# A change to a kernel

A Trainium2 kernel in raw Bass. Each change is traced through the code before it is run; then its result is given, and at the end why.

## The inputs

From the reference program:

~~~python
kernel_name = 'mk_xattn_ffn_d2_seqx_r4_07a3d7'
~~~

The reference program's inputs, by name, type and shape:

~~~text
x: float32 [4, 1024, 256]
ctx_1024: float32 [4, 154, 256]
mask_BxSxS2_ik1: int32 [4, 1024, 154]
mask_Bx1xSxS2_ff0: float32 [4, 1, 1024, 154]
L0_xattn_w_q: float32 [256, 256]
L0_xattn_b_q: float32 [256]
L0_xattn_w_k: float32 [256, 256]
L0_xattn_b_k: float32 [256]
L0_xattn_w_v: float32 [256, 256]
L0_xattn_b_v: float32 [256]
L0_xattn_w_o: float32 [256, 256]
L0_xattn_b_o: float32 [256]
L0_ffn_Wg: float32 [8, 256]
L0_ffn_W1: float32 [8, 512, 256]
L0_ffn_W2: float32 [8, 512, 256]
L0_ffn_W3: float32 [8, 256, 512]
L1_xattn_wo_w: float32 [256, 256]
L1_xattn_wo_b: float32 [256]
L1_ffn_w_gate: float32 [704, 256]
L1_ffn_w_up: float32 [704, 256]
L1_ffn_w_down: float32 [256, 704]
~~~

## The kernel

This version passes the check below. Parts that the changes do not touch are left out, as marked.

~~~python
from contextlib import ExitStack, contextmanager
import numpy as np
import concourse.bass as bass
from concourse import mybir
F32, F32R, BF16, I32, U32 = (mybir.dt.float32, mybir.dt.float32r, mybir.dt.bfloat16, mybir.dt.int32,
                             mybir.dt.uint32)
ALU = mybir.AluOpType
ACT = mybir.ActivationFunctionType
AX = mybir.AxisListType
P = 128
LOG_P = 7
B, S, D = 4, 1024, 256
SK = 154
H, DK = 16, 16
TOK = B * S
NT = TOK // P
BLK = 512
NB = TOK // BLK
TPB = BLK // P
KC = D // P
# ... lines 21 to 33 left out
def layer_norm(nc, sb, sem, stats, tag):
# ... lines 35 to 39 left out
    def vector(e):
        e.tensor_tensor(total[:], stats[:, :, 1], stats[:, :, 4], ALU.add).then_inc(moments, 1)
        e.tensor_tensor(gap[:], stats[:, :, 1], stats[:, :, 4], ALU.subtract).then_inc(moments, 1)
        e.tensor_tensor(spread[:], stats[:, :, 2], stats[:, :, 5], ALU.add).then_inc(moments, 1)
# ... lines 44 to 68 left out
def wait_apart(e, sem, value):
    if not isinstance(value, int):
        value = e.to_reg(value)
        e.wait_ge(sem, 1)
    e.wait_ge(sem, value)
@contextmanager
def stage_semaphores(nc, prefix):
    used = []
    def sem(name):
        used.append(nc.alloc_semaphore(name=prefix + name))
        return used[-1]
    yield sem
    nc.clear_and_free_semaphores(used)
    nc.all_engine_barrier()
def constants(nc, ident, ident_b):
    with ExitStack() as ctx:
        sem = ctx.enter_context(stage_semaphores(nc, "id_"))
        zeroed, drawn = sem("zeroed"), sem("drawn")
        block = ctx.enter_context(nc.Block())
        @block.gpsimd
        def _(e):
            e.memset(ident[:], 0.0).then_inc(zeroed, 1)
            e.wait_ge(zeroed, 1)
            e.affine_select(out=ident[:], in_=ident[:], compare_op=ALU.not_equal, fill=1.0, base=0,
                            pattern=[[-1, P]], channel_multiplier=1).then_inc(drawn, 1)
            e.wait_ge(drawn, 1)
            e.tensor_copy(ident_b[:], ident[:]).then_inc(drawn, 1)
# ... lines 96 to 105 left out
def normalise_block(e, X, xn, rstd, shift, n, k, xn_ready):
    for t in range(TPB):
        T = n * TPB + t
        e.activation(xn[:, k, t, :], X[:, T, :], ACT.Identity, bias=shift[:, bass.ds(T, 1)],
                     scale=rstd[:, bass.ds(T, 1)]).then_inc(xn_ready, 1)
# ... lines 111 to 115 left out
def prepare_keys(nc, X, stats, fw, x, ctxT, wkT, bk, wvT, bv, key_parts, v_dram):
    with ExitStack() as ctx:
        def sb(name, shape, dt=F32):
            return ctx.enter_context(nc.sbuf_tensor("pk_" + name, shape, dt))
        sem = ctx.enter_context(stage_semaphores(nc, "pk_"))
# ... lines 121 to 128 left out
        w_loaded, stored = sem("w_loaded"), sem("stored")
# ... lines 130 to 132 left out
        x_stats, fw_zeroed = sem("x_stats"), sem("fw_zeroed")
        block = ctx.enter_context(nc.Block())
        @block.gpsimd
        def _(e):
            e.memset(fw[:], 0.0).then_inc(fw_zeroed, 1)
            e.wait_ge(fw_zeroed, 1)
        @block.sync
        def _(e):
            e.dma_start(cT[:], ctxT.rearrange("(c p) t -> p c t", p=P)).then_inc(w_loaded, 16)
            e.dma_start(wk[:], wkT.rearrange("(c p) t -> p c t", p=P)).then_inc(w_loaded, 16)
            e.dma_start(wv[:], wvT.rearrange("(c p) t -> p c t", p=P)).then_inc(w_loaded, 16)
            e.dma_start(bks[:], bk).then_inc(w_loaded, 16)
            e.dma_start(bvs[:], bv.partition_broadcast(P)).then_inc(w_loaded, 16)
            for q in range(4):
                e.dma_start(X[:, q * 8:q * 8 + 8, :], x[q * 8:q * 8 + 8].rearrange("n p d -> p n d")
                            ).then_inc(x_loaded[q], 16)
            for l, steps in ((1, 4), (0, 8)):
                e.wait_ge(cut, steps)
                for i in range(3):
                    e.dma_start(key_parts[l, i].rearrange("(c p) t -> p c t", p=P), parts[l][:, i, :, :]
                                ).then_inc(stored, 16)
            e.wait_ge(v_taken, 2 * B)
            for b in range(B):
                e.dma_start(v_dram[b, 0:KM, :], vm[:, b, :]).then_inc(stored, 16)
                e.dma_start(v_dram[b, KM:SK, :], vr[:, b, :]).then_inc(stored, 16)
            e.wait_ge(stored, 16 * (6 + 2 * B))
        @block.tensor
        def _(e):
            e.wait_ge(w_loaded, 80)
            for m in range(KC):
                for a in range(2):
                    for c in range(KC):
                        mm = e.matmul(ps[:, 2 * m + a, 0:half], wk[:, c, m * P:(m + 1) * P],
                                      cT[:, c, a * half:(a + 1) * half], start=(c == 0), stop=(c == KC - 1))
                    mm.then_inc(k_ready, 1)
            for b in range(B):
                if b >= 2:
                    e.wait_ge(v_taken, 2 * (b - 1))
                for r, (lo, n) in enumerate(((0, KM), (KM, KR))):
                    for c in range(KC):
                        mm = e.matmul(ps[0:n, 4 + 2 * (b % 2) + r, 0:D], cT[:, c, b * SK + lo:b * SK + lo + n],
                                      wv[:, c, :], start=(c == 0), stop=(c == KC - 1))
                    mm.then_inc(v_ready, 1)
        @block.vector
        def _(e):
            e.wait_ge(w_loaded, 80)
            def split(src, p, n):
                e.tensor_copy(p[:, 0], src).then_inc(cut, 1)
                e.wait_ge(cut, n + 1)
                e.tensor_tensor(rest[:], src, p[:, 0], ALU.subtract).then_inc(cut, 1)
# ... lines 183 to 185 left out
                e.tensor_tensor(p[:, 2], rest[:], p[:, 1], ALU.subtract).then_inc(cut, 1)
                e.wait_ge(cut, n + 4)
            def quarter_stats(q):
                e.wait_ge(x_loaded[q], 16)
                with e.Fori(0, NT // 16) as i:
                    for t in range(4):
                        tile_stats(e, X, stats, q * (NT // 4) + 4 * i + t).then_inc(x_stats, 1)
# ... lines 193 to 209 left out
            e.wait_ge(x_stats, NT)
def prepare_queries(nc, X, stats, ident, query_parts, wqT=None, bq=None):
    tag = "q0_" if wqT is not None else "q1_"
    with ExitStack() as ctx:
        def sb(name, shape, dt=F32):
            return ctx.enter_context(nc.sbuf_tensor(tag + name, shape, dt))
        sem = ctx.enter_context(stage_semaphores(nc, tag))
        project = wqT is not None
        rstd, shift, norm_ready, ln_vector, ln_scalar = layer_norm(nc, sb, sem, stats, "")
# ... lines 219 to 224 left out
        w_loaded, zero_bias = sem("w_loaded"), sem("zero_bias")
# ... lines 226 to 229 left out
        block = ctx.enter_context(nc.Block())
        @block.sync
        def _(e):
            if project:
                e.dma_start(wq[:], wqT.rearrange("(c p) t -> p c t", p=P)).then_inc(w_loaded, 16)
                e.dma_start(bqs[:], bq).then_inc(w_loaded, 16)
            def body(n, k, i, more):
                e.wait_ge(part2, n + 1)
                e.dma_start(query_parts.rearrange("c (m p) t -> p (c m) t", p=P)[:, :, bass.ts(n, BLK)],
                            parts[:, k].rearrange("p c m t -> p (c m) t")).then_inc(stored[k], 16)
            block_pairs(e, body)
            for k in range(2):
                e.wait_ge(stored[k], 16 * (NB // 2))
        @block.scalar
        def _(e):
            ln_scalar(e)
            e.wait_ge(norm_ready, 1)
            e.wait_ge(w_loaded if project else zero_bias, 32 if project else 1)
            def body(n, k, i, more):
                if more:
                    e.wait_ge(tp_ready, n + 1)
                    normalise_block(e, X, xn, rstd, shift, n + 2, k, xn_ready)
                e.wait_ge(src_ready, n + 1)
                if reused(n):
                    e.wait_ge(stored[k], 16 * i)
                for m in range(KC):
                    e.activation(parts[:, k, 0, m, :], src[:, k, m, :], ACT.Identity, bias=bqs[:, m:m + 1]
                                 ).then_inc(part0, 1)
            for k in range(2):
                normalise_block(e, X, xn, rstd, shift, k, k, xn_ready)
            block_pairs(e, body)
        @block.tensor
        def _(e):
            def turn(n, k):
                e.wait_ge(xn_ready, TPB * (n + 1))
                if reused(n):
                    e.wait_ge(xnT_ready if project else rest_ready, KC * (n - 1))
                transpose_block(e, tp, xn, ident, k, tp_ready)
            def body(n, k, i, more):
                if project:
                    e.wait_ge(xnT_ready, KC * (n + 1))
                    if reused(n):
                        e.wait_ge(rest_ready, KC * (n - 1))
                    for m in range(KC):
                        for c in range(KC):
                            mm = e.matmul(qp[:, k, m, :], wq[:, c, m * P:(m + 1) * P], xnT[:, k, c, :],
                                          start=(c == 0), stop=(c == KC - 1))
                    mm.then_inc(qp_ready, 1)
                if more:
                    turn(n + 2, k)
            if project:
                e.wait_ge(w_loaded, 32)
            for k in range(2):
                turn(k, k)
            block_pairs(e, body)
        @block.vector
        def _(e):
# ... lines 287 to 309 left out
            if project:
                e.wait_ge(w_loaded, 32)
# ... lines 312 to 319 left out
def attention(nc, tag, X, stats, ident, ident_b, query_parts, key_parts, v_dram, mask, maskT, woT, bo, exact_mask, relu,
# ... lines 321 to 323 left out
    with ExitStack() as ctx:
        def sb(name, shape, dt=F32):
            return ctx.enter_context(nc.sbuf_tensor(tag + name, shape, dt))
        def pb(name, shape, dt=F32):
            return ctx.enter_context(nc.psum_tensor(tag + name, shape, dt))
        sem = ctx.enter_context(stage_semaphores(nc, tag))
# ... lines 330 to 354 left out
        w_loaded, v_clear, ones_set, spread_set, k2_ones = (
            sem(s) for s in ("w_loaded", "v_clear", "ones_set", "spread_set", "k2_ones"))
# ... lines 357 to 369 left out
        x_step, x_last, x_stats = sem("x_step"), sem("x_last"), sem("x_stats")
# ... lines 371 to 382 left out
        block = ctx.enter_context(nc.Block())
        @block.sync
        def _(e):
# ... lines 386 to 413 left out
            e.dma_start(wo[:], woT.rearrange("(c p) t -> p c t", p=P)).then_inc(w_loaded, 16)
            e.dma_start(bos[:], bo.partition_broadcast(P)).then_inc(w_loaded, 16)
# ... lines 416 to 448 left out
        def _(e):
# ... lines 450 to 461 left out
            e.tensor_copy(identm[:], ident[:]).then_inc(spread_set, 1)
            for j in range(4):
                e.tensor_copy(spread_f[0:32, 32 * j:32 * j + KR], ident[0:32, 0:KR]).then_inc(spread_set, 1)
# ... lines 465 to 498 left out
            def residuals(n):
                bias = bos[:].unsqueeze(1).to_broadcast([P, TPB, D])
                steps = 2 if relu else 1
                rows = X[:, bass.ts(n - 1, TPB), :]
# ... lines 503 to 509 stand in the diff
                e.tensor_tensor(rows, o[:], rows, ALU.add).then_inc(x_ready, 1)
            convert1(0, 0, 0)
# ... lines 512 to 514 left out
            def body(b, first, last):
                if not first:
                    spread_values(b)
                for k in range(2):
# ... lines 519 to 523 left out
                    if not (first and k == 0):
# ... lines 525 to 527 left out
        def _(e):
            e.wait_ge(spread_set, 6)
            e.wait_ge(w_loaded, 32)
# ... lines 531 to 643 left out
        def _(e):
            def evacuate(n, k, g):
# ... lines 646 to 648 left out
                e.activation(CT[:, k, g, :], CX[:, g % 2, :], ACT.Copy).then_inc(ct_ready, 1)
            def context_T(T):
# ... lines 651 to 653 left out
                e.activation(cnT[:].rearrange("p c t -> p (c t)"), Y1[:, 0:D], ACT.Copy).then_inc(cnT_ready, 1)
            def take_out(n, t):
# ... lines 656 to 658 left out
                e.activation(o[:, t, :], Y1[:, D:2 * D], ACT.Copy).then_inc(o_taken, 1)
            def turned_block(b, k):
# ... lines 661 to 663 left out
                e.activation(nT[:, k, :], Y0b[0:3 * H, 0:BLK], ACT.Copy).then_inc(nT_ready, 1)
# ... lines 665 to 690 left out
        def _(e):
# ... lines 692 to 704 left out
            def cut_max(n, b, k):
# ... lines 706 to 712 left out
                e.scalar_tensor_tensor(out=r[0], in0=rmax[:, k], scalar=-1.0, in1=p[0], op0=ALU.mult,
                                       op1=ALU.subtract).then_inc(nparts_step, 1)
# ... lines 715 to 717 left out
                e.tensor_tensor(r[1], r[0], p[1], ALU.subtract).then_inc(nparts_step, 1)
# ... lines 719 to 731 left out
            def residual(T):
# ... lines 733 to 740 left out
                tile_stats(e, X, stats, T).then_inc(x_stats, 1)
# ... lines 742 to 748 left out
            e.wait_ge(w_loaded, 32)
# ... lines 750 to 753 left out
            def body(b, first, last):
                if not first:
                    copy_keys(b)
                for k in range(2):
                    n = 2 * b + k
                    ahead, behind = not (last and k == 1), not (first and k == 0)
                    for u in range(NU2):
# ... lines 761 to 768 left out
                        if u >= NU2 - TPB and not (isinstance(n, int) and n < 2):
                            e.wait_ge(x_ready, n - 1)
                            tile_stats(e, X, stats, TPB * (n - 2) + u - (NU2 - TPB)).then_inc(x_stats, 1)
            batches(e, body)
            normalise(TPB * (NB - 1))
            for t in range(TPB):
# ... lines 775 to 777 left out
                tile_stats(e, X, stats, TPB * (NB - 2) + t).then_inc(x_stats, 1)
            e.wait_ge(x_stats, NT)
FI = 704
# ... lines 781 to 795 left out
    amax, _, inv, v, m = q
# ... lines 797 to 817 left out
def fp4_weights(fw):
    return (fw[:, 0:GU].rearrange("p (a d) -> p a d", d=D),
            fw[:, GU:GU + DN].rearrange("p (a f) -> p a f", f=FI))
def load_fp4_weights(e, fw, w_gate, w_up, w_down, loaded):
    gu, dn = fp4_weights(fw)
    for s, w in enumerate((w_gate, w_up)):
        e.dma_start(gu[:, s * FIC:s * FIC + FIC - 1, :],
                    w[0:(FIC - 1) * P, :].rearrange("(f p) d -> p f d", p=P)).then_inc(loaded, 16)
        e.dma_start(gu[0:LAST, s * FIC + FIC - 1, :], w[(FIC - 1) * P:FI, :]).then_inc(loaded, 16)
    for c in range(KC):
        e.dma_start(dn[:, c, :], w_down[c * P:(c + 1) * P, :]).then_inc(loaded, 16)
NE, FE = 8, 512
FC = FE // P
TOP = 2
MB = (TOP * TOK + NE * (P - 1)) // P + 1
# ... lines 833 to 842 stand in the diff
        gate_of = outer.enter_context(nc.sbuf_tensor("m_gate_of", [P, MB], F32))
# ... lines 844 to 856 stand in the diff
        sem = ctx.enter_context(stage_semaphores(nc, "r_"))
        rstd, shift, norm_ready, ln_vector, ln_scalar = layer_norm(nc, sb, sem, stats, "")
        xn, xnT, wg = sb("xn", [P, 2, TPB, D]), sb("xnT", [P, 2, KC, BLK]), sb("wg", [P, KC, NE])
# ... lines 860 to 868 left out
        acc_v = acc_dram[0:TOK].rearrange("(t p) d -> p t d", p=P)
        xn_v = xn_dram[0:TOK].rearrange("(t p) d -> p t d", p=P)
        block = ctx.enter_context(nc.Block())
        @block.sync
        def _(e):
            e.dma_start(wg[:], wgT.rearrange("(c p) t -> p c t", p=P)).then_inc(wg_loaded, 16)
            e.wait_ge(zeroed, 1)
            e.dma_start(acc_dram[TOK:TOK + P, :], zero[:]).then_inc(stored, 16)
            e.dma_start(xn_dram[TOK:TOK + P, :], zero[:]).then_inc(stored, 16)
            def body(n, k, i, more):
# ... lines 879 to 888 stand in the diff
        @block.scalar
        def _(e):
            ln_scalar(e)
            e.wait_ge(norm_ready, 1)
            def body(n, k, i, more):
                if more:
                    e.wait_ge(tp_ready, n + 1)
                    e.wait_ge(xn_stored[k], 16 * (i + 1))
                    normalise_block(e, X, xn, rstd, shift, n + 2, k, xn_ready)
            for k in range(2):
                normalise_block(e, X, xn, rstd, shift, k, k, xn_ready)
            block_pairs(e, body)
        @block.tensor
        def _(e):
            def turn(n, k):
                e.wait_ge(xn_ready, TPB * (n + 1))
                if reused(n):
                    e.wait_ge(xnT_ready, KC * (n - 1))
                transpose_block(e, tp, xn, ident, k, tp_ready)
            def body(n, k, i, more):
                e.wait_ge(xnT_ready, KC * (n + 1))
                if reused(n):
                    e.wait_ge(index_ready, TPB * (n - 1))
                for t in range(TPB):
                    for c in range(KC):
                        mm = e.matmul(lg[:, k, t * NE:(t + 1) * NE], xnT[:, k, c, t * P:(t + 1) * P],
                                      wg[:, c, :], start=(c == 0), stop=(c == KC - 1), skip_group_check=True)
                mm.then_inc(lg_ready, 1)
                if more:
                    turn(n + 2, k)
            e.wait_ge(wg_loaded, 16)
            for k in range(2):
                turn(k, k)
            block_pairs(e, body)
        @block.vector
        def _(e):
# ... lines 925 to 930 left out
            def body(n, k, i, more):
# ... lines 932 to 934 left out
                for t in range(TPB):
                    e.max(top[:, k, t, :], lg[:, k, t * NE:(t + 1) * NE]).then_inc(best_ready, 1)
                if more:
                    context(n + 2, k)
                for t in range(TPB):
                    wait_apart(e, best_ready, n * TPB + t + 1)
                    e.max_index(top_i[:, k, t, :], top[:, k, t, :], lg[:, k, t * NE:(t + 1) * NE]
                                ).then_inc(index_ready, 1)
                e.wait_ge(index_ready, TPB * (n + 1))
                e.tensor_copy(best[:, bass.ts(n, TPB), :], top[:, k]).then_inc(kept, 1)
                e.tensor_copy(best_i[:, bass.ts(n, TPB), :], top_i[:, k]).then_inc(kept, 1)
            e.memset(zero[:], 0.0).then_inc(zeroed, 1)
            ln_vector(e)
            for k in range(2):
                context(k, k)
# ... lines 950 to 956 stand in the diff
        sem = ctx.enter_context(stage_semaphores(nc, "s_"))
        count_i, count = sb("count_i", [P, P], I32), sb("count", [P, P])
        token_i, token1 = sb("token_i", [P, NT], I32), sb("token1", [P, NT])
        empty_i, empty = sb("empty_i", [P, 1], I32), sb("empty", [P, 1])
        before, ones = sb("before", [P, P], BF16), sb("ones", [P, P], BF16)
# ... lines 962 to 965 left out
        one_hot = sb("one_hot", [P, TOP, NT, NE])
        both = sb("both", [P, NT, NE], BF16)
        total = sb("total", [P, NE, NT])
        running = sb("running", [P, NE, NT])
        n_i, n_f = sb("n_i", [P, NE], I32), sb("n_f", [P, NE])
        b_end, b_start = sb("b_end", [P, NE]), sb("b_start", [P, NE])
        place = sb("place", [P, NT, NE])
        picked = sb("picked", [P, NT, NE])
# ... lines 974 to 976 left out
        passed, passed_n = sb("passed", [P, MB, NE]), sb("passed_n", [P, MB])
        who = sb("who", [P, 2, TOP, SG, P])
        there = sb("there", [P, 2, TOP, SG, MB])
        what = sb("what", [P, 2, TOP, SG, 2, MB])
        row_f, filled = sb("row_f", [P, MB]), sb("filled", [P, MB])
# ... lines 982 to 987 stand in the diff
        block = ctx.enter_context(nc.Block())
        @block.gpsimd
        def _(e):
            e.iota(count_i[:], pattern=[[1, P]], base=0, channel_multiplier=0).then_inc(drawn, 1)
            e.iota(token_i[:], pattern=[[P, NT]], base=1, channel_multiplier=1).then_inc(drawn, 1)
            e.iota(empty_i[:], pattern=[[0, 1]], base=TOK, channel_multiplier=1).then_inc(drawn, 1)
# ... lines 994 to 999 left out
                            pattern=[[-1, P]], channel_multiplier=1).then_inc(drawn, 1)
            e.wait_ge(drawn, 5)
            e.tensor_copy(before[:], before_f[:]).then_inc(const_ready, 1)
# ... lines 1003 to 1008 stand in the diff
                        e.wait_ge(there_ready, TOP * (2 * i + k) + c + 1)
                        e.tensor_tensor(what[:, k, c, :, 1, :], there[:, k, c],
                                        gate[:, c, bass.ts(2 * i + k, SG)].unsqueeze(2).to_broadcast([P, SG, MB]),
                                        ALU.mult).then_inc(gates_ready, 1)
        @block.scalar
# ... lines 1014 to 1019 stand in the diff
            e.wait_ge(both_ready, 1)
            m = both[:].rearrange("p t e -> p (t e)")
            e.matmul(ps[:, 0, 0:NT * NE], before[:], m, start=True, stop=True)
            e.matmul(ps[:, 1, 0:NT * NE], ones[:], m, start=True, stop=True).then_inc(counts_ready, 1)
            e.matmul(ps[:, 2, 0:P], zeros[:], zeros[:], start=True, stop=False, skip_group_check=True)
            e.matmul(ps[:, 2, P:2 * MB], zeros[:], zeros[:, 0:2 * MB - P], start=False, stop=False,
                     skip_group_check=True).then_inc(hot_used, 2)
            with e.Fori(0, NT // (2 * SG)) as i:
                for k in range(2):
                    e.wait_ge(who_ready, TOP * (2 * i + k + 1))
                    e.wait_ge(token_ready, TOP * (2 * i + k + 1))
                    e.wait_ge(gates_ready, TOP * (2 * i + k + 1))
                    for t in range(SG):
                        for c in range(TOP):
                            mm = e.matmul(ps[:, 2, 0:2 * MB], who[:, k, c, t, :],
                                          what[:, k, c, t].rearrange("p a b -> p (a b)"), start=False, stop=False,
                                          skip_group_check=True)
                    mm.then_inc(hot_used, 1)
        @block.vector
        def _(e):
            steps = [0]
            def chain(ins):
                steps[0] += 1
                ins.then_inc(step, 1)
                e.wait_ge(step, steps[0])
            e.tensor_tensor(diff[:], best[:, :, 1], best[:, :, 0], ALU.subtract).then_inc(diff_ready, 1)
# ... lines 1046 to 1082 left out
            with e.Fori(0, NT // (2 * SG)) as i:
                for k in range(2):
                    e.wait_ge(hot_used, 2 * i + k + 1)
                    tiles = bass.ts(2 * i + k, SG)
                    for c in range(TOP):
                        e.tensor_tensor(there[:, k, c], block_no[:, c, tiles].unsqueeze(2).to_broadcast([P, SG, MB]),
                                        count[:, 0:MB].unsqueeze(1).to_broadcast([P, SG, MB]), ALU.is_equal
                                        ).then_inc(there_ready, 1)
                    for c in range(TOP):
# ... lines 1092 to 1095 left out
                        e.tensor_tensor(what[:, k, c, :, 0, :], there[:, k, c],
                                        token1[:, tiles].unsqueeze(2).to_broadcast([P, SG, MB]), ALU.mult
                                        ).then_inc(token_ready, 1)
            e.wait_ge(hot_used, NT // SG + 2)
            chain(e.tensor_copy(gate_of[:], ps[:, 2, MB:2 * MB]))
            chain(e.tensor_scalar(filled[:], ps[:, 2, 0:MB], 0.0, None, ALU.is_equal))
            chain(e.tensor_scalar(row_f[:], filled[:], empty[:, 0:1], -1.0, ALU.mult, ALU.add))
# ... lines 1103 to 1109 stand in the diff
            return ctx.enter_context(nc.sbuf_tensor("e_" + name, shape, dt))
        def pb(name, shape):
            return ctx.enter_context(nc.psum_tensor("e_" + name, shape, F32))
# ... lines 1113 to 1129 stand in the diff
            def run(e):
                for j in range(3):
                    body(e, j, j % 2, j // 2)
                with e.Fori(1, (MB - 4) // 2) as i:
                    body(e, 2 * i + 1, 1, i)
                    body(e, 2 * i + 2, 0, i + 1)
                for j in range(MB - 3, MB):
# ... lines 1137 to 1140 left out
        def there(j, ahead):
            return not (isinstance(j, int) and j + ahead >= MB)
        def late(j, n):
            return not (isinstance(j, int) and j < n)
        block = ctx.enter_context(nc.Block())
        @block.gpsimd
        def _(e):
# ... lines 1148 to 1154 left out
            def add(j, k):
                e.wait_ge(y_ready, j + 1)
                e.wait_ge(out_ready, j + 1)
                if late(j, 1):
                    wait_apart(e, added, 16 * j)
                e.indirect_dma_start(out=acc_dram, out_offset=bass.IndirectOffsetOnAxis(ap=row_out[:, k, :], axis=0),
                                     in_=y[:, k, :], in_offset=None, compute_op=ALU.add).then_inc(added, 16)
# ... lines 1162 to 1168 left out
            e.wait_ge(acc_stored, 16)
            blocks(body)(e)
            add(MB - 1, 1)
            e.wait_ge(added, 16 * MB)
# ... lines 1173 to 1182 stand in the diff
                e.wait_ge(gathered[k], 16 * (nth + 1))
                if late(j, 1):
                    e.wait_ge(xgT_ready, j)
                for c in range(KC):
                    mm = e.transpose(xt[:, c * P:(c + 1) * P], xg[:, k, c * P:(c + 1) * P], ident[:])
                mm.then_inc(xt_ready, 1)
            def hidden(j, k):
                x = e.value_load(expert_of[0:1, bass.ds(j, 1)], min_val=0, max_val=NE - 1)
# ... lines 1191 to 1193 left out
                for h, W in ((h1, W1), (h2, W2)):
                    for c in range(KC):
                        mm = e.matmul(h[:, k, :], xgT[:, k, c, :],
                                      W[:, bass.ds(x, 1), c, :].rearrange("p e f -> p (e f)"), start=(c == 0),
                                      stop=(c == KC - 1))
                    mm.then_inc(h_ready, 1)
# ... lines 1200 to 1218 stand in the diff
                if there(j, 1):
                    turn_x(j + 1, 1 - k, nth if k == 0 else nth + 1)
                if not is_first(j):
                    down(j - 1, 1 - k)
# ... lines 1223 to 1229 stand in the diff
        def _(e):
            def context(j, k):
                e.wait_ge(xt_ready, j + 1)
                if late(j, 2):
                    e.wait_ge(h_ready, 2 * (j - 1))
                e.activation(xgT[:, k].rearrange("p c t -> p (c t)"), xt[:, 0:D], ACT.Copy).then_inc(xgT_ready, 1)
            def body(e, j, k, nth):
                e.wait_ge(h_ready, 2 * j + 1)
                if late(j, 2):
                    e.wait_ge(hid_ready, j - 1)
                e.activation(act[:, k, :], h1[:, k, :], ACT.Silu).then_inc(act_ready, 1)
                if there(j, 1):
                    context(j + 1, 1 - k)
# ... lines 1243 to 1249 stand in the diff
        def _(e):
            def row_for_gather(j, k, nth):
# ... lines 1252 to 1257 stand in the diff
                e.tensor_copy(row_out[:, k, :], row_of[:, bass.ds(j, 1)]).then_inc(out_ready, 1)
                e.wait_ge(yp_ready, j + 1)
                e.tensor_scalar(y[:, k, :], yp[:, 0:D], gate_of[:, bass.ds(j, 1)], None, ALU.mult
                                ).then_inc(y_ready, 1)
# ... lines 1262 to 1266 left out
            def quantise_share(i, part):
                src = fw[:, bass.ts(i, WSHARE)]
# ... lines 1269 to 1278 left out
            def body(e, j, k, nth):
# ... lines 1280 to 1282 left out
                e.wait_ge(h_ready, 2 * j + 2)
                if late(j, 2):
                    e.wait_ge(ht_ready, j - 1)
# ... lines 1286 to 1291 stand in the diff
                    quantise_share(nth - 1 - (1 - k), 1 - k)
            row_for_gather(0, 0, 0)
# ... lines 1294 to 1299 stand in the diff
                    for t in range(4):
                        tile_stats(e, X, stats, q * (NT // 4) + 4 * i + t).then_inc(x_stats, 1)
            e.wait_ge(x_stats, NT)
def transpose_weights(nc, ident, fw, wgu, wd):
    with ExitStack() as ctx:
        sem = ctx.enter_context(stage_semaphores(nc, "w_"))
        gu, dn = fp4_weights(fw)
        tp = ctx.enter_context(nc.psum_tensor("w_tp", [P, 8, BLK], F32))
        tp_ready, high_ready, low_ready = sem("tp_ready"), sem("high_ready"), sem("low_ready")
# ... lines 1309 to 1319 left out
        block = ctx.enter_context(nc.Block())
        @block.tensor
        def _(e):
            for i, (src, m, n, _) in enumerate(jobs):
                if i >= 8:
                    e.wait_ge(low_ready, i - 7)
                e.transpose(tp[0:m, i % 8, 0:n], src, ident[0:src.shape[0], 0:src.shape[0]]).then_inc(tp_ready, 1)
        @block.scalar
        def _(e):
            for i, (_, m, n, out) in enumerate(jobs):
                e.wait_ge(tp_ready, i + 1)
                e.activation(out[:, 0], tp[0:m, i % 8, 0:n], ACT.Copy).then_inc(high_ready, 1)
        @block.vector
        def _(e):
            for i, (_, m, n, out) in enumerate(jobs):
                e.wait_ge(high_ready, i + 1)
                e.tensor_tensor(out[:, 1], tp[0:m, i % 8, 0:n], out[:, 0].bitcast(F32), ALU.subtract
                                ).then_inc(low_ready, 1)
            e.wait_ge(low_ready, len(jobs))
def fp4_feed_forward(nc, X, stats, ident, fw, y):
    with ExitStack() as ctx:
        def sb(name, shape, dt=F32):
            return ctx.enter_context(nc.sbuf_tensor("f_" + name, shape, dt))
        def pb(name, shape):
            return ctx.enter_context(nc.psum_tensor("f_" + name, shape, F32))
        sem = ctx.enter_context(stage_semaphores(nc, "f_"))
        wgu, wd = sb("wgu", [P, 2, KC, 2 * FI], F32R), sb("wd", [P, 2, FIC, D], F32R)
        transpose_weights(nc, ident, fw, wgu, wd)
        rstd, shift, norm_ready, ln_vector, ln_scalar = layer_norm(nc, sb, sem, stats, "f_")
# ... lines 1349 to 1352 left out
        act, hid, hq, hqT = (sb("act", [P, 2, FI]), sb("hid", [P, FI]), sb("hq", [P, 2, FI]),
# ... lines 1354 to 1356 left out
        xt, ht, yp = pb("xt", [P, BLK]), pb("ht", [P, 2, BLK]), pb("yp", [P, BLK])
        xn_ready, x_measured, x_step, xq_ready, xt_ready, x_high, x_low, x_chain = (sem(s) for s in (
# ... lines 1359 to 1363 left out
        yp_ready, o_ready = sem("yp_ready"), sem("o_ready")
# ... lines 1365 to 1367 left out
        def steps(body):
# ... lines 1369 to 1383 left out
        block = ctx.enter_context(nc.Block())
        @block.scalar
        def _(e):
            ln_scalar(e)
            e.wait_ge(norm_ready, 1)
            def normalise(t, k):
                if late(t, 2):
                    e.wait_ge(x_measured, t - 1)
                e.activation(xn[:, k, :], X[:, t, :], ACT.Identity, bias=shift[:, bass.ds(t, 1)],
                             scale=rstd[:, bass.ds(t, 1)]).then_inc(xn_ready, 1)
            def x_T(t, k):
# ... lines 1395 to 1397 left out
                e.activation(xqT[:, k, 0].rearrange("p c t -> p (c t)"), xt[:, 0:D], ACT.Copy).then_inc(x_high, 1)
# ... lines 1399 to 1404 left out
            def h_T(t, k):
                e.wait_ge(ht_ready, t + 1)
                if late(t, 2):
                    e.wait_ge(yp_ready, t - 1)
                for dst, src in h_pieces(k):
                    e.activation(dst[0], src, ACT.Copy).then_inc(h_high, 1)
            def output(t, k, half):
                e.wait_ge(yp_ready, t + 1)
                if late(t, 2):
                    e.wait_ge(stored[k], 16 * half)
                e.activation(o[:, k, :], yp[:, 0:D], ACT.Copy).then_inc(o_ready, 1)
# ... lines 1416 to 1432 left out
        def _(e):
# ... lines 1434 to 1458 left out
            def h_rest(t, k):
                for i, (dst, src) in enumerate(h_pieces(k)):
                    e.wait_ge(h_high, 3 * t + (1 if i == 0 else 3))
                    e.tensor_tensor(dst[1], src, dst[0].bitcast(F32), ALU.subtract).then_inc(h_low, 1)
# ... lines 1463 to 1487 left out
        def _(e):
            def finish_x(t, k):
# ... lines 1490 to 1493 left out
                def chain(ins):
                    count[0] = count[0] + 1
                    ins.then_inc(x_step, 1)
                    e.wait_ge(x_step, count[0])
                fp4_scale(e, q_x[k]).then_inc(x_step, 1)
# ... lines 1499 to 1518 left out
        def _(e):
# ... lines 1520 to 1547 left out
            def down(t, k):
# ... lines 1549 to 1557 left out
                mm.then_inc(yp_ready, 1)
# ... lines 1559 to 1568 left out
            steps(body)(e)
        @block.sync
        def _(e):
            def body(e, t, k, half):
                if there(t, -2):
                    e.wait_ge(o_ready, t - 1)
                    e.dma_start(y[t - 2], o[:, k, :]).then_inc(stored[k], 16)
            steps(body)(e)
            for k in range(2):
# ... lines 1578 to 1584 stand in the diff
        def dram(name, shape, dt=F32):
            return nc.dram_tensor(name, shape, dt, kind="Internal").ap()
        key_parts = dram("key_parts", (2, 3, D, CTX), BF16)
        query_parts = dram("query_parts", (3, D, TOK), BF16)
        v_dram = dram("v_dram", (B, SK, D))
        xn_dram, acc_dram = dram("xn_dram", (TOK + P, D)), dram("acc_dram", (TOK + P, D))
        fw = ctx.enter_context(nc.sbuf_tensor("fw", [P, FW], F32))
        constants(nc, ident, ident_b)
        prepare_keys(nc, X, stats, fw, a["x"].rearrange("b (t p) d -> (b t) p d", p=P), a["ctxT"], a["wkT"], a["bk"],
                     a["wvT"], a["bv"], key_parts, v_dram)
        prepare_queries(nc, X, stats, ident, query_parts, a["wqT"], a["bq"])
        with ExitStack() as layer:
            W1 = layer.enter_context(nc.sbuf_tensor("W1", [P, NE, KC, FE], F32))
            sem = layer.enter_context(stage_semaphores(nc, "w1_"))
            w1_loaded = sem("loaded")
            def load_w1(e):
                for x in range(NE):
                    e.dma_start(W1[:, x], a["w1T"][x].rearrange("(c p) f -> p c f", p=P)).then_inc(w1_loaded, 16)
            attention(nc, "a0_", X, stats, ident, ident_b, query_parts, key_parts[0], v_dram,
# ... lines 1604 to 1611 stand in the diff
                      a["mask1"].rearrange("b o (t p) s -> (b o t) p s", p=P),
                      a["mask1T"], a["wo1T"], a["bo1"], True, True)
        y = out.rearrange("b (t p) d -> (b t) p d", p=P)
        if STAGES >= 4:
            fp4_feed_forward(nc, X, stats, ident, fw, y)
        else:
            with nc.semaphore("dbg") as dbg, nc.Block() as block:
                @block.sync
                def _(e):
                    e.dma_start(y.rearrange("n p d -> p n d"), X[:]).then_inc(dbg, 16)
                    e.wait_ge(dbg, 16)
STAGES = 4
# ... lines 1624 to 1652 left out
~~~

## The check

Each version is built for the chip and then run in the instruction-level simulator with its race detector on. The run must end, and the outputs must be finite and agree with the reference within bounds. A version can fail by a data race, a semaphore race, a deadlock, NaN or inf, wrong values, a read of memory that it has not written, or a refusal by the build. The simulator fills memory that was never written with NaN and refuses most reads of bytes that still belong to an earlier tile.

## Change 1, to the kernel above

~~~diff
--- before.py
+++ after.py
@@ -503,7 +503,7 @@
                 e.wait_ge(w_loaded, 32)
                 e.wait_ge(o_taken, TPB * n)
                 e.tensor_tensor(o[:], o[:], bias, ALU.add).then_inc(x_step, 1)
-                e.wait_ge(x_step, steps * (n - 1) + 1)
+                wait_apart(e, x_step, steps * (n - 1) + 1)
                 if relu:
                     e.tensor_scalar(o[:], o[:], 0.0, None, ALU.max).then_inc(x_step, 1)
                     e.wait_ge(x_step, steps * n)
@@ -833,10 +833,10 @@
 assert MB % 2 == 0
 WSHARE = -(-(GU + DN) // (MB // 2 - 3) // QB) * QB
 FW = WSHARE * (MB // 2 - 3)
-def mixture_of_experts(nc, X, stats, ident, xn_dram, acc_dram, wgT, W1, w1_loaded, w2T, w3T, fw, w_gate, w_up, w_down):
+def mixture_of_experts(nc, X, give_up_x, stats, ident, xn_dram, acc_dram, wgT, W1, w1_loaded, w2T, w3T, fw, w_gate, w_up, w_down):
     with ExitStack() as outer:
         W2 = outer.enter_context(nc.sbuf_tensor("m_W2", [P, NE, KC, FE], F32))
-        W3 = outer.enter_context(nc.sbuf_tensor("m_W3", [P, NE, FC, D], F32))
+        W3_low = outer.enter_context(nc.sbuf_tensor("m_W3_low", [P, NE, FC, D], F32R))
         best = outer.enter_context(nc.sbuf_tensor("m_best", [P, NT, 8], F32))
         best_i = outer.enter_context(nc.sbuf_tensor("m_best_i", [P, NT, 8], U32))
         row_of = outer.enter_context(nc.sbuf_tensor("m_row_of", [P, MB], U32))
@@ -844,13 +844,13 @@
         expert_of = outer.enter_context(nc.sbuf_tensor("m_expert_of", [P, MB], I32))
         sem = outer.enter_context(stage_semaphores(nc, "m_"))
         w_loaded, acc_stored = sem("w_loaded"), sem("acc_stored")
-        route(nc, X, stats, ident, xn_dram, acc_dram, wgT, w2T, w3T, W2, W3, best, best_i, w_loaded,
-              acc_stored)
-        sort_pairs(nc, ident, best, best_i, row_of, gate_of, expert_of)
-        experts(nc, X, stats, ident, xn_dram, acc_dram, W1, W2, W3, row_of, gate_of, expert_of, fw,
+        route(nc, X, stats, ident, xn_dram, acc_dram, wgT, w2T, W2, best, best_i, w_loaded, acc_stored)
+        give_up_x()
+        W3_high = outer.enter_context(nc.sbuf_tensor("m_W3_high", [P, NE, FC, D], F32R, side="right"))
+        sort_pairs(nc, w3T, W3_high, W3_low, acc_stored, best, best_i, row_of, gate_of, expert_of)
+        experts(nc, ident, xn_dram, acc_dram, W1, W2, (W3_high, W3_low), row_of, gate_of, expert_of, fw,
                 w_gate, w_up, w_down, w1_loaded, w_loaded, acc_stored)
-def route(nc, X, stats, ident, xn_dram, acc_dram, wgT, w2T, w3T, W2, W3, best, best_i, w_loaded,
-              acc_stored):
+def route(nc, X, stats, ident, xn_dram, acc_dram, wgT, w2T, W2, best, best_i, w_loaded, acc_stored):
     with ExitStack() as ctx:
         def sb(name, shape, dt=F32):
             return ctx.enter_context(nc.sbuf_tensor("r_" + name, shape, dt))
@@ -879,10 +879,9 @@
                 e.wait_ge(xn_ready, TPB * (n + 1))
                 e.dma_start(xn_v[:, bass.ts(n, TPB), :], xn[:, k]).then_inc(xn_stored[k], 16)
             block_pairs(e, body)
+            e.dma_start(acc_v, X[:]).then_inc(acc_stored, 16)
             for x in range(NE):
                 e.dma_start(W2[:, x], w2T[x].rearrange("(c p) f -> p c f", p=P)).then_inc(w_loaded, 16)
-                e.dma_start(W3[:, x], w3T[x].rearrange("(c p) f -> p c f", p=P)).then_inc(w_loaded, 16)
-            e.dma_start(acc_v, X[:]).then_inc(acc_stored, 16)
             e.wait_ge(stored, 32)
             for k in range(2):
                 e.wait_ge(xn_stored[k], 16 * (NB // 2))
@@ -950,7 +949,7 @@
             block_pairs(e, body)
             e.wait_ge(kept, 2 * NB)
 SG = 4
-def sort_pairs(nc, ident, best, best_i, row_of, gate_of, expert_of):
+def sort_pairs(nc, w3T, W3_high, W3_low, acc_stored, best, best_i, row_of, gate_of, expert_of):
     with ExitStack() as ctx:
         def sb(name, shape, dt=F32):
             return ctx.enter_context(nc.sbuf_tensor("s_" + name, shape, dt))
@@ -982,6 +981,9 @@
         ps = ctx.enter_context(nc.psum_tensor("s_ps", [P, 3, BLK], F32))
         const_ready, drawn, both_ready, counts_ready, ediff_ready, diff_ready = (
             sem(s) for s in ("const_ready", "drawn", "both_ready", "counts_ready", "ediff_ready", "diff_ready"))
+        w3 = sb("w3", [P, 2, FC, D])
+        w3_loaded = [sem(f"w3_loaded{k}") for k in range(2)]
+        high_ready, low_ready = sem("high_ready"), sem("low_ready")
         step, hot_used = sem("step"), sem("hot_used")
         who_ready, there_ready, token_ready, gates_ready = (
             sem(s) for s in ("who_ready", "there_ready", "token_ready", "gates_ready"))
@@ -1003,6 +1005,11 @@
             e.tensor_copy(count[:], count_i[:]).then_inc(const_ready, 1)
             e.tensor_copy(token1[:], token_i[:]).then_inc(const_ready, 1)
             e.tensor_copy(empty[:], empty_i[:]).then_inc(const_ready, 1)
+            for x in range(NE):
+                e.wait_ge(high_ready, x + 1)
+                e.tensor_tensor(W3_low[:, x], w3[:, x % 2], W3_high[:, x].bitcast(F32), ALU.subtract
+                                ).then_inc(low_ready, 1)
+            e.wait_ge(low_ready, NE)
             with e.Fori(0, NT // (2 * SG)) as i:
                 for k in range(2):
                     for c in range(TOP):
@@ -1014,6 +1021,16 @@
         def _(e):
             e.wait_ge(diff_ready, 1)
             e.activation(ediff[:], diff[:], ACT.Exp).then_inc(ediff_ready, 1)
+            e.wait_ge(acc_stored, 16)
+            for x in range(NE):
+                e.wait_ge(w3_loaded[x % 2], 16 * (x // 2 + 1))
+                e.activation(W3_high[:, x], w3[:, x % 2], ACT.Copy).then_inc(high_ready, 1)
+        @block.sync
+        def _(e):
+            for x in range(NE):
+                if x >= 2:
+                    e.wait_ge(low_ready, x - 1)
+                e.dma_start(w3[:, x % 2], w3T[x].rearrange("(c p) f -> p c f", p=P)).then_inc(w3_loaded[x % 2], 16)
         @block.tensor
         def _(e):
             e.wait_ge(const_ready, 7)
@@ -1103,7 +1120,7 @@
             chain(e.tensor_tensor(row_f[:], row_f[:], ps[:, 2, 0:MB], ALU.add))
             chain(e.tensor_tensor(row_f[:], row_f[:], filled[:], ALU.add))
             chain(e.tensor_copy(row_of[:], row_f[:]))
-def experts(nc, X, stats, ident, xn_dram, acc_dram, W1, W2, W3, row_of, gate_of, expert_of, fw,
+def experts(nc, ident, xn_dram, acc_dram, W1, W2, W3, row_of, gate_of, expert_of, fw,
             w_gate, w_up, w_down, w1_loaded, w_loaded, acc_stored):
     with ExitStack() as ctx:
         def sb(name, shape, dt=F32):
@@ -1113,17 +1130,16 @@
         sem = ctx.enter_context(stage_semaphores(nc, "e_"))
         row_in, row_out = sb("row_in", [P, 2, 1], U32), sb("row_out", [P, 2, 1], U32)
         xg, xgT = sb("xg", [P, 2, D]), sb("xgT", [P, 2, KC, P])
-        act, hid, hidT = sb("act", [P, 2, FE]), sb("hid", [P, 2, FE]), sb("hidT", [P, 2, FC, P])
+        act, hid, hidT = sb("act", [P, 2, FE]), sb("hid", [P, 2, FE]), sb("hidT", [P, 2, 2, FC, P], F32R)
         y = sb("y", [P, 2, D])
         xt = pb("xt", [P, BLK])
         h1, h2 = pb("h1", [P, 2, BLK]), pb("h2", [P, 2, BLK])
         ht, yp = pb("ht", [P, BLK]), pb("yp", [P, BLK])
         gathered = [sem(f"gathered{k}") for k in range(2)]
         in_ready, out_ready, xt_ready, xgT_ready, h_ready, act_ready, hid_ready, ht_ready, hidT_ready, yp_ready, \
-            y_ready, added, x_stats = (sem(s) for s in (
+            y_ready, added, hl_ready = (sem(s) for s in (
                 "in_ready", "out_ready", "xt_ready", "xgT_ready", "h_ready", "act_ready", "hid_ready", "ht_ready",
-                "hidT_ready", "yp_ready", "y_ready", "added", "x_stats"))
-        loaded = [sem(f"loaded{q}") for q in range(4)]
+                "hidT_ready", "yp_ready", "y_ready", "added", "hl_ready"))
         fw_loaded, fw_step = sem("fw_loaded"), sem("fw_step")
         share = quantiser(sb, "share", WSHARE)
         def blocks(body):
@@ -1173,10 +1189,7 @@
         @block.sync
         def _(e):
             load_fp4_weights(e, fw, w_gate, w_up, w_down, fw_loaded)
-            e.wait_ge(added, 16 * MB)
-            for q in range(4):
-                e.dma_start(X[:, q * (NT // 4):(q + 1) * (NT // 4), :],
-                            acc_dram[0:TOK].rearrange("(q t p) d -> q p t d", q=4, p=P)[q]).then_inc(loaded[q], 16)
+            e.wait_ge(fw_loaded, 96)
         @block.tensor
         def _(e):
             def turn_x(j, k, nth):
@@ -1200,19 +1213,20 @@
             def turn_hidden(j, k):
                 e.wait_ge(hid_ready, j + 1)
                 if late(j, 1):
-                    e.wait_ge(hidT_ready, j)
+                    e.wait_ge(hl_ready, j)
                 for c in range(FC):
                     mm = e.transpose(ht[:, c * P:(c + 1) * P], hid[:, k, c * P:(c + 1) * P], ident[:])
                 mm.then_inc(ht_ready, 1)
             def down(j, k):
                 x = e.value_load(expert_of[0:1, bass.ds(j, 1)], min_val=0, max_val=NE - 1)
-                e.wait_ge(hidT_ready, j + 1)
+                e.wait_ge(hl_ready, j + 1)
                 if late(j, 1):
                     e.wait_ge(y_ready, j)
                 for c in range(FC):
-                    mm = e.matmul(yp[:, 0:D], hidT[:, k, c, :],
-                                  W3[:, bass.ds(x, 1), c, :].rearrange("p e f -> p (e f)"), start=(c == 0),
-                                  stop=(c == FC - 1))
+                    for i, (hi, wi) in enumerate(((0, 0), (0, 1), (1, 0))):
+                        mm = e.matmul(yp[:, 0:D], hidT[:, k, hi, c, :],
+                                      W3[wi][:, bass.ds(x, 1), c, :].rearrange("p e f -> p (e f)"),
+                                      start=(c == 0 and i == 0), stop=(c == FC - 1 and i == 2))
                 mm.then_inc(yp_ready, 1)
             def body(e, j, k, nth):
                 hidden(j, k)
@@ -1223,7 +1237,7 @@
                 turn_hidden(j, k)
             turn_x(0, 0, 0)
             e.wait_ge(w1_loaded, 16 * NE)
-            e.wait_ge(w_loaded, 32 * NE)
+            e.wait_ge(w_loaded, 16 * NE)
             blocks(body)(e)
             down(MB - 1, 1)
         @block.scalar
@@ -1243,7 +1257,7 @@
                 e.wait_ge(ht_ready, j + 1)
                 if late(j, 2):
                     e.wait_ge(yp_ready, j - 1)
-                e.activation(hidT[:, k].rearrange("p c t -> p (c t)"), ht[:], ACT.Copy).then_inc(hidT_ready, 1)
+                e.activation(hidT[:, k, 0].rearrange("p c t -> p (c t)"), ht[:], ACT.Copy).then_inc(hidT_ready, 1)
             context(0, 0)
             blocks(body)(e)
         @block.vector
@@ -1252,6 +1266,11 @@
                 if late(j, 2):
                     e.wait_ge(gathered[k], 16 * nth)
                 e.tensor_copy(row_in[:, k, :], row_of[:, bass.ds(j, 1)]).then_inc(in_ready, 1)
+            def hidden_rest(j, k):
+                e.wait_ge(hidT_ready, j + 1)
+                e.tensor_tensor(hidT[:, k, 1].rearrange("p c t -> p (c t)"), ht[:],
+                                hidT[:, k, 0].rearrange("p c t -> p (c t)").bitcast(F32), ALU.subtract
+                                ).then_inc(hl_ready, 1)
             def out(j, k):
                 if late(j, 2):
                     e.wait_ge(added, 16 * (j - 1))
@@ -1286,6 +1305,7 @@
                 e.tensor_tensor(hid[:, k, :], h2[:, k, :], act[:, k, :], ALU.mult).then_inc(hid_ready, 1)
                 if not is_first(j):
                     out(j - 1, 1 - k)
+                hidden_rest(j, k)
                 if isinstance(j, int) and j == 2:
                     e.wait_ge(fw_loaded, 96)
                 if not isinstance(j, int):
@@ -1294,6 +1314,19 @@
             row_for_gather(1, 1, 0)
             blocks(body)(e)
             out(MB - 1, 1)
+def reload(nc, X, stats, acc_dram):
+    with ExitStack() as ctx:
+        sem = ctx.enter_context(stage_semaphores(nc, "l_"))
+        x_stats = sem("x_stats")
+        loaded = [sem(f"loaded{q}") for q in range(4)]
+        block = ctx.enter_context(nc.Block())
+        @block.sync
+        def _(e):
+            for q in range(4):
+                e.dma_start(X[:, q * (NT // 4):(q + 1) * (NT // 4), :],
+                            acc_dram[0:TOK].rearrange("(q t p) d -> q p t d", q=4, p=P)[q]).then_inc(loaded[q], 16)
+        @block.vector
+        def _(e):
             for q in range(4):
                 e.wait_ge(loaded[q], 16)
                 with e.Fori(0, NT // 16) as i:
@@ -1578,7 +1611,8 @@
                 e.wait_ge(stored[k], 16 * (NT // 2))
 def xattn_ffn_kernel(nc, a, out):
     with ExitStack() as ctx:
-        X = ctx.enter_context(nc.sbuf_tensor("X", [P, NT, D], F32))
+        first = ctx.enter_context(ExitStack())
+        X = first.enter_context(nc.sbuf_tensor("X", [P, NT, D], F32, side="right"))
         stats = ctx.enter_context(nc.sbuf_tensor("stats", [P, NT, 6], F32))
         ident = ctx.enter_context(nc.sbuf_tensor("ident", [P, P], F32))
         ident_b = ctx.enter_context(nc.sbuf_tensor("ident_b", [P, P], BF16))
@@ -1604,8 +1638,11 @@
                       a["mask0"].rearrange("b (t p) s -> (b t) p s", p=P), a["mask0T"], a["woT"], a["bo"],
                       False, False, load_w1)
             if STAGES >= 2:
-                mixture_of_experts(nc, X, stats, ident, xn_dram, acc_dram, a["wgT"], W1, w1_loaded, a["w2T"], a["w3T"],
+                mixture_of_experts(nc, X, first.close, stats, ident, xn_dram, acc_dram, a["wgT"], W1, w1_loaded, a["w2T"], a["w3T"],
                                fw, a["w_gate"], a["w_up"], a["w_down"])
+        if STAGES >= 2:
+            X = ctx.enter_context(nc.sbuf_tensor("X_after_experts", [P, NT, D], F32, side="right"))
+            reload(nc, X, stats, acc_dram)
         if STAGES >= 3:
             prepare_queries(nc, X, stats, ident, query_parts)
             attention(nc, "a1_", X, stats, ident, ident_b, query_parts, key_parts[1], a["ctx"],
~~~

### Trace

1. Hunks in order.
- 503: the register wait on `x_step` becomes `wait_apart`.
- 833 and 844: `W3` becomes `W3_low` (left) and `W3_high` (right), both F32R. `give_up_x()` closes X between `route` and `sort_pairs`.
- 879: `route` stores X to `acc_dram` before the W2 loads; the W3 loads go.
- 950–1021: `sort_pairs` gains `w3[P,2,FC,D]`, four semaphores, a GpSimd subtract loop, a ScalarE copy loop and a sync block.
- 1103–1294: in `experts`, `hidT` doubles as F32R, `hl_ready` appears, `down` issues 12 matmuls, and the reload leaves.
- 1314: `reload` is a stage of its own.
- 1578 and 1604: X goes on the right and is allocated again later as `X_after_experts`.

2. `wait_apart(e, x_step, steps * (n - 1) + 1)`. For n=1 the value is 1. For n=7 it is 13 with relu and 7 without. The extra `e.wait_ge(sem, 1)` asks for 1, never above the target, so it cannot block anything the second wait would pass. The add just before increments the same semaphore. The wait for the add's completion is kept.

3. Do the bytes of `W3_high` collide with X? X is 32·256·4 = 32768 bytes; `W3_high` is 8·4·256·4 = 32768, from the same side once X is closed. The last reads of X in `route` are ScalarE's `normalise_block`, closed by the stage's barrier, and the DMA `e.dma_start(acc_v, X[:])`, which may still run past the block since sync does not wait for it. The first writer of `W3_high` is ScalarE, after `e.wait_ge(acc_stored, 16)`. The Trainium skill's DMA page says that the full 16 means all data landed, so the source has been read. `acc_stored` belongs to the "m_" stage, gets one increment of 16, and is not cleared with "r_". GpSimd touches `W3_high` only after `high_ready`. That line closes the overlap.

4. The `w3` ring. Sync loads x=0 and x=1 at once. At x=2 it waits `low_ready` ≥ 1, meaning subtract 0 is complete, which itself followed copy 0 through `high_ready` ≥ 1. So both readers of slot 0 are done. At x=5 it waits for 4, that is subtract 3 in slot 1; at x=7 for 6, subtract 5. ScalarE waits per slot: x=6 asks `w3_loaded[0]` ≥ 64, after loads 0, 2, 4, 6. Load 6 is issued only after load 4 was consumed, so increments of two loads do not mix in one semaphore. The last loads are waited for by ScalarE, and GpSimd ends with `e.wait_ge(low_ready, NE)`.

5. Does this loop deadlock sorting? GpSimd increments its constants' `const_ready` before the loop. ScalarE first waits `diff_ready`, which Vector raises at its first printed instruction, gives `ediff_ready`, then waits only on DMAs. So GpSimd leaves the loop and serves the gates; Vector's `there_ready` does not depend on the W3 loop. No cycle.

6. Operands there. GpSimd reads and writes SBUF only: `w3` in F32, `W3_high[:, x].bitcast(F32)`, and out F32R, all [P,4,256]. The rounded high part is subtracted from the full value, the same form that `transpose_weights` uses on Vector. The Trainium skill does not say how GpSimd rounds to F32R; the residue is already small, so either rounding leaves a tiny error.

7. Space in `sort_pairs`. W1, W2, `W3_low` and `W3_high` take 131072 bytes. MB is 72, so fw is 33 shares of a rounded 136, about 19–21 KB for a rounding of 16 or 32. The constants and `m_` tables take about 4.4 KB. The printed sort tensors sum to about 43 KB with `w3` (8192), `what` (9216), `who` (8192) and `there` (4608); a few lines are left out. That is near 200 KB against roughly 212992 bytes usable: some 10 KB spare, more than the small hidden tensors seem to need. `experts` grows by 4 KiB of `hidT` and is smaller overall.

8. `w_loaded`. `route` now issues eight W2 loads, 128 in all; PE waits `16 * NE` = 128. Right. W3 readiness comes from the end of `sort_pairs`: all of `W3_low` is awaited, and each subtract followed its copy.

9. The `ht` bank in `experts`. PE transposes block j after `hl_ready` ≥ j, so `hidden_rest(j-1)` is complete, which had waited `hidT_ready` ≥ j, so ScalarE's copy is complete too. Vector reads `ht` only after ScalarE finishes. No two engines are in the bank together. Vector has one PSUM input, `ht`, which is legal.

10. `hidT` slots. At j=2 ScalarE waits `yp_ready` ≥ 1, so `down(0)` has read slot 0, both halves. Vector writes half 1 after ScalarE's copy, hence behind the same wait. `down(j)` waits `hl_ready` ≥ j+1, which covers both halves.

11. Does the new blocking of Vector close a cycle? At j=0 Vector gives `hid_ready` 1, then waits `hidT_ready` 1. PE runs `hidden(0)`, `turn_x(1)` (rows 0 and 1 were both issued beforehand), then `turn_hidden(0)`; ScalarE does `context(1)`, then the copy. Vector moves on. At middle j, `out(j-1)` waits `yp_ready` ≥ j; PE's `down(j-1)` needs `hl_ready` ≥ j, given in Vector's previous body, and `y_ready` ≥ j-1, given there as well. Then `turn_hidden(j)` needs `hid_ready` j+1, already given before `out`. PE reaches `turn_x(j+1)` ahead of `down(j-1)` and so was already a prerequisite of `out`; the added dependence is only `turn_hidden(j)` and its copy. At j=71 there is no `turn_x`; `hidden_rest(71)` runs and `down(71)` sees 72. No cycle.

12. `down` numerics: high·high, high·low, low·high, twelve matmuls, `start` only at c=0,i=0 and `stop` only at c=3,i=2. Both operands are F32R, with 256 moving columns in one bank. The dropped low·low term is negligible.

13. Removed waits. Sync's `added` wait went with the reload; GpSimd still ends with `e.wait_ge(added, 16 * MB)` before the stage's barrier, so `reload` reads finished `acc_dram`. Sync waits `fw_loaded` 96, six loads of 16, which agrees.

14. `reload` writes all four quarters of `X_after_experts` after `W3_high` is released and PE has finished. Vector waits `loaded[q]`, and 4·2·4 = 32 statistics meet `x_stats` NT. Later stages take the rebound X. Dropped arguments (`ident` in `sort_pairs`, X and stats in `experts`) have no use in the printed lines.

15. The riskiest access is ScalarE's write of `W3_high` over X while the store may run; `e.wait_ge(acc_stored, 16)` closes it. The remaining doubt is the space total in `sort_pairs` and the builder's view of F32R written by GpSimd. A pass is expected.

Verdict before the run: it passes the check (chance of passing: 80 in 100).

### Result

The version passed the check.

## Why change 1 passed

A near version deadlocked:

~~~text
DeadlockException: Deadlock detected!
simulate(): machine quiescent with 9 timeline(s) still parked — deadlock:
  The program has branches, so an instruction said to be still to come may never run.
  Core 0: PE is stuck at I-6484 (TensorLoad, kernel.py:1203): m_w_loaded (Sem101) is 128 and must be >= 256. Everything found on this core that adds to it has run; SP I-5402 (DMACopy, kernel.py:884) is the last in program order.
[cut]
~~~

From that version to this one:

~~~diff
--- before.py
+++ after.py
@@ -1238,5 +1238,5 @@
             turn_x(0, 0, 0)
             e.wait_ge(w1_loaded, 16 * NE)
-            e.wait_ge(w_loaded, 32 * NE)
+            e.wait_ge(w_loaded, 16 * NE)
             blocks(body)(e)
             down(MB - 1, 1)
~~~

The rule comes from the code: the last value that a wait asks for must be reachable by the increments that remain. Earlier, `route` loaded `W2` and `W3` in one loop, two DMAs of 16 per expert, so PE's `e.wait_ge(w_loaded, 32 * NE)` asked for 256. The change drops the `W3` load, and the loop now issues eight `W2` loads, worth 128. The passing version asks for `16 * NE`, which is 128, and PE proceeds.

The near version keeps `32 * NE`. The message shows it: `m_w_loaded` is 128, must be >= 256, and every adder found has run, so PE is parked at I-6484 for ever. The new source of `W3` needs no count in `w_loaded`: GpSimd closes its `W3` loop in `sort_pairs` with `e.wait_ge(low_ready, NE)`, after ScalarE wrote `W3_high`, and that stage ends before `experts` starts.

The other risk is the bytes that X gave up. `W3_high` takes 32768 bytes on the right side, as X did, while X's store may still be reading. ScalarE's `e.wait_ge(acc_stored, 16)` orders its first write behind that store; the Trainium skill's DMA page says the full 16 means that all data landed. A version without that wait was not run.

On a chip. No chip run of this version is shown, and a pass in the simulator leaves that open.

The trace in hindsight. The forecast was right. Step 8 decided it: eight loads of 16 make 128 and the wait is `16 * NE`. Step 7 is false in one sum: "The printed sort tensors sum to about 43 KB"; the printed tensors recount to 41,960 bytes. The printed total is then roughly 196,500 to 198,600 bytes of about 212,800, the range coming from a guessed `QB`; the tensors left out are not counted. Step 6 left open how GpSimd handles F32R, and step 7 the space; the pass settles both for the build and the simulator only. Step 5 rested partly on left-out GpSimd and Vector lines. Its sentence "Vector's `there_ready` does not depend on the W3 loop" holds only for the first two turns: from the third, Vector waits for a `hot_used` that PE raises after `gates_ready`, which GpSimd gives after the W3 loop. No cycle follows, because the W3 loop waits for nothing that comes from `there_ready`. Step 4's "GpSimd ends with" is also wrong: the gates loop follows that wait.

To carry over. When a change removes one of several DMAs that add to a shared semaphore, recount the increments that remain against every wait on it, and find what now orders the data whose load moved.
